# A change to a kernel

A Trainium2 kernel in raw Bass. Each change is traced through the code before it is run; then its result is given, and at the end why.

## The inputs

The reference program's inputs, by name, type and shape:

~~~text
x: float32 [4, 512, 256]
ctx_1024: float32 [4, 512, 256]
L0_ffn_rms_w: float32 [256]
L0_ffn_gate_w: float32 [8, 256]
L0_ffn_W1: float32 [8, 256, 1024]
L0_ffn_b1: float32 [8, 1024]
L0_ffn_W2: float32 [8, 1024, 256]
L0_ffn_b2: float32 [8, 256]
L1_xattn_Wq: float32 [256, 256]
L1_xattn_bq: float32 [256]
L1_xattn_Wk: float32 [256, 256]
L1_xattn_bk: float32 [256]
L1_xattn_Wv: float32 [256, 256]
L1_xattn_bv: float32 [256]
L1_xattn_Wo: float32 [256, 256]
L1_xattn_bo: float32 [256]
L1_ffn_gate_w: float32 [256, 8]
L1_ffn_w1: float32 [8, 256, 1024]
L1_ffn_w2: float32 [8, 1024, 256]
~~~

## The kernel

This version passes the check below. Parts that the changes do not touch are left out, as marked.

~~~python
from contextlib import ExitStack
import concourse.bass as bass
from concourse import mybir
ALU = mybir.AluOpType
ACT = mybir.ActivationFunctionType
AX = mybir.AxisListType
F32 = mybir.dt.float32
F32R = mybir.dt.float32r
BF16 = mybir.dt.bfloat16
I32 = mybir.dt.int32
U32 = mybir.dt.uint32
P = 128
B, T, D = 4, 512, 256
H, HD = 16, 16
E, F = 8, 1024
NT = B * T // P
TB = T // P
DC = D // P
FC = F // P
HG = 4
NG = H // HG
SLOTS = B * NG
STEPS = SLOTS * TB
VW = 32
PAIR = 2
HALF_P = P // 2
QK_ROWS = 3 * HD
BIAS_ROWS = 4
MAX_ROWS = 2 * PAIR
AHEAD = 8
# ... lines 31 to 50 left out
def rsqrt(dve, chain, y, x, tmp, scale, eps):
    v, u = tmp
    chain.link(dve.tensor_scalar(v, x, scale, eps, ALU.mult, ALU.add))
# ... lines 54 to 61 left out
def attention_schedule(layer):
# ... lines 63 to 74 left out
    if layer == 0:
        first = [("q", 0), ("q", 1)]
        q_at = {i: (-6, -4)[i % 2] if i < 4 else 16 * (i // 2) - (26, 22)[i % 2] for i in range(2, 2 * B)}
        for i, t in q_at.items():
            put(("q", i), t)
    else:
        first = [("qt", 0), ("qt", 1), ("q", 0), ("q", 1)]
        q_at = {i: (-7, -5)[i % 2] if i < 4 else 16 * (i // 2) - (30, 26)[i % 2] for i in range(2, 2 * B)}
        for i, t in q_at.items():
# ... lines 84 to 94 left out
    for jobs in pieces.values():
        jobs.sort(key=lambda job: -job[1])
    steps = range(-AHEAD, STEPS + 12)
    index = {}
    for job in first + [job for t in steps for pos in range(2) for job, n in pieces.get((t, pos), []) if n == 0]:
        index[job] = len(index)
    for jobs in ended.values():
        jobs.sort(key=lambda job: index[job])
    return first, pieces, ended, steps, index, q_at
def ring_schedule():
    place, owner = {}, []
    for t in range(-AHEAD, STEPS):
        for half in range(2):
            for kind, n in (("s", 2 * t + half), ("m", 2 * (t + AHEAD) + half)):
# ... lines 109 to 112 left out
def attention(nc, m, layer, dram):
    first, pieces, ended, steps, index, q_at = attention_schedule(layer)
# ... lines 115 to 119 left out
    NV = 2 if layer == 0 else B
    with ExitStack() as ctx:
# ... lines 122 to 125 left out
        ka = sb("ka", [P, 2, NG, PAIR, T], F32R)
        qa = sb("qa", [P, 2, NG, PAIR, T], F32R)
        probs = sb("probs", [P, 3, HG, T], F32)
        vaug = sb("vaug", [P, NV, TB, H, VW], F32)
        qx = sb("qx", [P, 2, DC, 2 * P], F32)
        qst = sb("qst", [P, 2, 2, DC, 2 * P], F32R)
        xn = sb("xn", [P, 2, 2, D], F32)
# ... lines 133 to 139 left out
        rstd = sb("rstd", [P, NT], F32)
        neg_mean = sb("neg_mean", [P, NT], F32)
        tmp = [sb(f"tmp{i}", [P, NT], F32) for i in range(2)]
        if layer == 0:
# ... lines 144 to 152 left out
            att = sb("att", [P, 2, TB, HG * HD], F32)
# ... lines 154 to 167 left out
        else:
            k_loaded = [[sem(f"k_loaded{i}{part}") for part in range(2)] for i in range(2)]
            v_full = sem("v_full")
# ... lines 171 to 179 left out
        xn_ready = sem("xn_ready")
        misc_full = sem("misc_full")
        misc_free = sem("misc_free")
        mx_full = sem("mx_full")
# ... lines 184 to 188 left out
        v_ready = sem("v_ready")
# ... lines 190 to 196 left out
        ring = m.ps_ring
# ... lines 198 to 203 left out
        def unit(kind, n):
            r = 2 * (place[kind, n] % 3)
            return ring[:, r:r + 2]
        def bank(job):
            return ring[:, index[job]] if layer == 1 and job in first else misc
        def groups(b, part):
            cut = 1 if b == 0 else 2
            return (0, cut) if part == 0 else (cut, NG)
        def store_keys(eng, b):
            for r, part in enumerate((0, 0, 1)):
                eng.dma_start(k_scr[b, r].rearrange(channels, p=P), kst[:, part].bitcast(F32)).then_inc(k_stored if b else k_first, 16)
        def store_queries(eng, i):
            b, j = i // 2, i % 2
            for r, part in enumerate((0, 1, 0)):
                eng.dma_start(q_scr[b, r, :, 2 * j * P:2 * (j + 1) * P].rearrange(channels, p=P), qst[:, j, part].bitcast(F32)).then_inc(q_stored[j] if b else q_first, 16)
        def keys_free(eng, b):
            if b == 1:
                eng.wait_ge(k_first, 48)
            elif b >= 2:
                eng.wait_ge(k_stored, 48 * (b - 1))
        def split_keys(eng, chain, b):
            keys_free(eng, b)
            chain.link(eng.tensor_copy(kst[:, 0], kf[:]))
            eng.tensor_tensor(kst[:, 1], kf[:], kst[:, 0].bitcast(F32), ALU.subtract).then_inc(k_ready, 1)
        def rotated_keys(eng, chain, b):
            eng.wait_ge(ctx_in[b % 2], 16 * n_ctx * (b // 2 + 1))
            if b:
                eng.wait_ge(k_ready, b)
            eng.tensor_tensor(kf[:], ctx_t[:, b % 2], cos_t[:].unsqueeze(1).to_broadcast([P, DC, T]), ALU.mult)
            eng.tensor_tensor(kf2[:, 0], ctx_t[:, b % 2, 1], sin_t[:], ALU.mult)
            chain.link(eng.tensor_tensor(kf2[:, 1], ctx_t[:, b % 2, 0], sin_t[:], ALU.mult))
            eng.tensor_tensor(kf[:, 0], kf[:, 0], kf2[:, 0], ALU.subtract)
            chain.link(eng.tensor_tensor(kf[:, 1], kf[:, 1], kf2[:, 1], ALU.add))
            split_keys(eng, chain, b)
        def split_queries(eng, chain, i):
            eng.wait_ge(misc_free, index["q", i] + 1)
            j = i % 2
            q = qx[:, j]
            if layer == 0:
                cos, sin = (z[:, 2 * P * j:2 * P * (j + 1)] for z in (cos_t, sin_t))
                eng.tensor_tensor(turn_a[:, j], q, cos.unsqueeze(1).to_broadcast([P, DC, 2 * P]), ALU.mult)
                eng.tensor_tensor(turn_b[:, j, 0], q[:, 1], sin, ALU.mult)
                chain.link(eng.tensor_tensor(turn_b[:, j, 1], q[:, 0], sin, ALU.mult))
                eng.tensor_tensor(q[:, 0], turn_a[:, j, 0], turn_b[:, j, 0], ALU.subtract)
                chain.link(eng.tensor_tensor(q[:, 1], turn_a[:, j, 1], turn_b[:, j, 1], ALU.add))
            if 2 <= i < 4:
                eng.wait_ge(q_first, 96)
            elif i >= 4:
                eng.wait_ge(q_stored[j], 48 * (i // 2 - 1))
            chain.link(eng.tensor_copy(qst[:, j, 0], q))
            eng.tensor_tensor(qst[:, j, 1], q, qst[:, j, 0].bitcast(F32), ALU.subtract).then_inc(q_ready, 1)
        with nc.Block() as block:
            @block.sync
            def _(sp):
                def load_ctx(b):
                    if b >= 2:
                        sp.wait_ge(k_ready, b - 1)
                        sp.wait_ge(v_ready, b - 1)
                    sp.dma_start(ctx_t[:, b % 2], dram["ctx_t"][b].rearrange("p (c t) -> p c t", c=DC)).then_inc(ctx_in[b % 2], 16)
                    sp.dma_start(ctx_v[:, b % 2], dram["ctx"][b].rearrange("p (j d) -> p j d", j=TB)).then_inc(ctx_in[b % 2], 16)
                def load_x(b):
                    sp.dma_start(x[:, TB * b:TB * (b + 1)], dram["x"][b].rearrange("p (j d) -> p j d", j=TB)).then_inc(x_in[b], 16)
                def load_y(b):
                    y = probs[:].rearrange("p a h t -> p (a h t)")[:, TB * D * b:TB * D * (b + 1)].rearrange("p (j d) -> p j d", j=TB)
                    sp.dma_start(y, dram["ys"][T * b:T * (b + 1)].rearrange("(j p) d -> p j d", p=P)).then_inc(x_in[b], 16)
                def rows_in_place(dst, scr, b, part, par):
                    g0, g1 = groups(b, part)
                    rows = slice(par * HALF_P, par * HALF_P + QK_ROWS)
                    cols = slice((par * HG * PAIR + PAIR * g0) * T, (par * HG * PAIR + PAIR * g1) * T)
                    return sp.dma_start(dst[rows, b % 2, g0:g1].rearrange("r g p t -> r (g p t)").bitcast(F32),
                                        scr[b].rearrange("r (d h) t -> (r d) (h t)", d=HD)[:, cols])
                def load_keys(b, part):
                    for par in range(2):
                        rows_in_place(ka, k_scr, b, part, par).then_inc(k_loaded[b % 2][part], 16)
                def load(b, part):
                    if part == 0:
                        if b == 0:
                            if layer == 0:
                                sp.wait_ge(k_first, 48)
                            sp.wait_ge(q_first, 96)
                        else:
                            if layer == 0:
                                sp.wait_ge(k_stored, 48 * b)
                            for j in range(2):
# ... lines 288 to 293 stand in the diff
                        rows_in_place(qa, q_scr, b, part, par).then_inc(loaded[part], 16)
                        if layer == 0:
                            rows_in_place(ka, k_scr, b, part, par).then_inc(loaded[part], 16)
                def load_max(s):
                    b, g = s // NG, s % NG
                    sp.wait_ge(misc_free, index["m", s] + 1)
                    if b >= 2:
                        sp.wait_ge(st_full, 8 * (s - 2 * NG + 1))
                    for par in range(2):
                        rows = slice(par * HALF_P + M_ROWS, par * HALF_P + S_ROWS)
                        sp.dma_start(qa[rows, b % 2, g].bitcast(F32),
                                     max_t[MAX_ROWS * par:MAX_ROWS * (par + 1), s % 2].bitcast(F32).unsqueeze(1).to_broadcast([MAX_ROWS, PAIR, T])).then_inc(max_in[s % 2], 16)
                if layer == 0:
                    load_x(0)
                    sp.dma_start(m.ident[:], dram["ident"]).then_inc(m.ident_in, 16)
                    sp.dma_start(ctx_t[:, 0], dram["ctx_t"][0].rearrange("p (c t) -> p c t", c=DC)).then_inc(ctx_in[0], 16)
                    sp.dma_start(cos_t[:], dram["cos_t"]).then_inc(consts_in, 16)
                    sp.dma_start(sin_t[:], dram["sin_t"]).then_inc(consts_in, 16)
                    sp.dma_start(ctx_v[:, 0], dram["ctx"][0].rearrange("p (j d) -> p j d", j=TB)).then_inc(ctx_in[0], 16)
                    for b in range(1, B):
                        load_x(b)
                    load_ctx(1)
                else:
                    load_y(0)
                    load_y(1)
                    load_keys(0, 0)
                    load_y(2)
                    load_y(3)
                    load_keys(0, 1)
                if layer == 0:
                    sp.wait_ge(k_ready, 1)
                    store_keys(sp, 0)
                sp.wait_ge(q_ready, 2)
                for i in range(2):
                    store_queries(sp, i)
                for part in range(2):
                    load(0, part)
                if layer == 1:
                    for part in range(2):
                        load_keys(1, part)
                for t in steps:
# ... lines 335 to 346 stand in the diff
                pool.memset(vaug[:, :, :, :, HD:HD + 1], 1.0)
                pool.memset(vaug[:, :, :, :, HD + 1:VW], 0.0).then_inc(vaug_set, 1)
                if layer == 0:
                    pool.wait_ge(x_in[0], 16)
                for par in range(2):
                    def constant_rows(dst, first, name):
                        rows = slice(par * HALF_P + first, par * HALF_P + first + 4)
                        src = (dram[name] if name == "k_select" else dram[name][par]).rearrange("r g p t -> r (g p t)")
                        pool.dma_start(dst[rows].rearrange("r f g p t -> r f (g p t)"),
                                       src.unsqueeze(1).to_broadcast([4, 2, NG * PAIR * T])).then_inc(rows_in, 16)
                    if layer == 0:
                        constant_rows(ka, QK_ROWS, "k_bias")
                        constant_rows(qa, QK_ROWS, "q_bias")
                    constant_rows(ka, M_ROWS, "k_select")
                def queries(i):
                    split_queries(pool, chain, i)
                    if i >= 2:
                        pool.wait_ge(q_ready, i + 1)
                        store_queries(pool, i)
                def keys(b):
                    rotated_keys(pool, chain, b)
                    if b:
                        pool.wait_ge(k_ready, b + 1)
                        store_keys(pool, b)
                def values(b):
                    if b >= 2:
                        pool.wait_ge(pv_done, 16 * (b - 1))
                    pool.wait_ge(vaug_set, 1)
                    pool.wait_ge(ctx_in[b % 2], 16 * n_ctx * (b // 2 + 1))
                    pool.tensor_copy(vaug[:, b % 2, :, :, 0:HD], ctx_v[:, b % 2].rearrange("p j (h d) -> p j h d", d=HD)).then_inc(v_ready, 1)
                if layer == 0:
                    pool.wait_ge(consts_in, 16 * n_const)
                    queries(0)
                    values(0)
                for t in steps:
                    if layer == 0:
                        for b in range(1, B):
                            if t == max(16 * b - 33, -AHEAD):
                                keys(b)
                            if t == 16 * b - 13:
                                values(b)
                    for pos in range(2):
                        for job in ended.get((t, pos), []):
                            if job[0] == "q":
                                queries(job[1])
                            if job[0] == "o" and layer == 0:
                                s = job[1]
                                b, g = s // NG, s % NG
                                pool.wait_ge(misc_free, index[job] + 1)
                                xs = x[:, TB * b:TB * (b + 1), g * HG * HD:(g + 1) * HG * HD]
                                pool.tensor_tensor(xs, xs, att[:, s % 2], ALU.add).then_inc(att_added, 1)
                    if layer == 1:
                        for b in range(B):
                            if t == max(16 * b - 12, -2):
                                pool.wait_ge(xn_ready, 4 * (b + 1))
                                pool.wait_ge(bo_ready, 1)
                                xs = x[:, TB * b:TB * (b + 1)]
                                pool.tensor_tensor(xs, xs, bo[:].unsqueeze(1).to_broadcast([P, TB, D]), ALU.add).then_inc(att_added, 1)
            @block.tensor
            def _(pe):
                def job_m(job, n):
                    s = job[1]
                    pe.wait_ge(neg_ready, s + 1)
                    for qt in range(TB):
                        ins = pe.transpose(misc[0:2 * MAX_ROWS, qt * P:(qt + 1) * P],
                                           neg_max[:, s % 2, qt].rearrange("p a c h -> p (a c h)").bitcast(F32), m.ident[:])
                    return ins
                def job_o(job, n):
                    s = job[1]
                    pe.wait_ge(out_copied, s + 1)
                    for qt in range(TB):
                        ins = pe.transpose(misc[:, qt * P:(qt + 1) * P], out_sb[:, s % 2, qt * P:(qt + 1) * P], m.ident[:])
                    return ins
                def job_xt(job, n):
                    i = job[1]
                    to = bank(job)
                    pe.wait_ge(xn_ready, 2 * (i + 1))
                    for c in range(DC):
                        for j in range(2):
                            ins = pe.transpose(to[:, (2 * c + j) * P:(2 * c + j + 1) * P], xn[:, i % 2, j, c * P:(c + 1) * P], m.ident[:])
# ... lines 427 to 434 left out
                def values(n):
                    b, half = n // 2, n % 2
                    if n >= 2:
                        pe.wait_ge(v_ready, n - 1)
                    for jj in range(2):
                        j = 2 * half + jj
                        for c in range(DC):
                            ins = pe.matmul(ring[:, 4 + n % 2, jj * D:(jj + 1) * D], ctx_t[:, b, c, j * P:(j + 1) * P], wv[:, c], start=(c == 0), stop=(c == DC - 1))
                    ins.then_inc(v_full, 1)
# ... lines 444 to 450 left out
                def job_at(job, n):
                    _, b, c = job
                    pe.wait_ge(misc_free, index["o", NG * b + NG - 1] + 1)
# ... lines 454 to 456 left out
                def job_a(job, jj):
                    _, b, half = job
                    qt = 2 * half + jj
# ... lines 460 to 478 left out
                def maxima_scores(n):
# ... lines 480 to 483 left out
                    b, g = s // NG, s % NG
                    for part in range(2):
                        if w == 0 and g == groups(b, part)[0]:
# ... lines 487 to 491 left out
                    to = take_unit("m", n)
                    for par in range(2):
                        rows = slice(par * HALF_P, par * HALF_P + M_ROWS)
                        ins = pe.matmul(to[:, par], qa[rows, b % 2, g, p, qt * P:(qt + 1) * P], ka[rows, b % 2, g, p], start=True, stop=True)
                    ins.then_inc(mx_full, 1)
                def scores(n):
                    if not 0 <= n < 2 * STEPS:
                        return
                    t, p = n // 2, n % 2
                    s, kc = t // TB, t % TB
                    b, g = s // NG, s % NG
                    if kc == 0 and p == 0:
                        pe.wait_ge(max_in[s % 2], 32 * (s // 2 + 1))
                    to = take_unit("s", n)
                    for par in range(2):
                        rows = slice(par * HALF_P, par * HALF_P + S_ROWS)
                        ins = pe.matmul(to[:, par], ka[rows, b % 2, g, p, kc * P:(kc + 1) * P], qa[rows, b % 2, g, p], start=True, stop=True)
                    ins.then_inc(st_full, 1)
                def weigh(t, half):
                    if not 0 <= t < STEPS:
                        return
                    s, kc = t // TB, t % TB
                    b, g = s // NG, s % NG
                    cols = slice(half * T // 2, (half + 1) * T // 2)
                    if half == 0:
                        pe.wait_ge(exp_done, 2 * t + 2)
                        if kc == 0:
                            pe.wait_ge(v_ready, b + 1 if layer == 0 else 2 * (b + 1))
                            if layer == 1:
                                pe.wait_ge(vaug_set, 1)
                            if s:
                                pe.wait_ge(out_copied, s)
                    for h in range(HG):
                        ins = pe.matmul(m.ps_out[VW * h:VW * (h + 1), cols], vaug[:, b % NV, kc, HG * g + h], probs[:, t % 3, h, cols],
                                        start=(kc == 0 and half == 0), stop=(kc == TB - 1 and half == 1), skip_group_check=True)
                    if half == 1:
                        ins.then_inc(pv_done, 1)
                pe.wait_ge(m.ident_in, 16)
                if layer == 1:
                    pe.wait_ge(m.a1_consts_in, 80)
                    for n in range(4):
                        values(n)
                for job in first:
                    for n in range(last_piece.get(job[0], 0) + 1):
                        piece(job, n)
                if layer == 1:
                    for n in range(4, 2 * B):
                        values(n)
                    bias_out()
                    keep_awake(24)
                    pe.wait_ge(misc_free, len(first))
                    pe.wait_ge(v_ready, 2 * B)
                    pe.wait_ge(bo_ready, 1)
                pe.wait_ge(rows_in, 16 * n_rows)
                for t in steps:
                    for half in range(2):
                        scores(2 * t + half)
                        maxima_scores(2 * (t + AHEAD) + half)
                        weigh(t - 1, half)
                        for job, n in pieces.get((t, half), []):
                            piece(job, n)
            @block.scalar
            def _(act):
                def act_job(job):
                    if job[0] in ("o", "a"):
                        return
                    act.wait_ge(misc_full, index[job] + 1)
                    if job[0] == "m":
                        s = job[1]
                        if s >= 2:
                            act.wait_ge(max_in[s % 2], 32 * (s // 2))
                        nc.scalar.copy(max_t[:, s % 2], misc[0:2 * MAX_ROWS]).then_inc(misc_free, 1)
                    elif job[0] == "qt":
                        nc.scalar.copy(xnt[:, job[1] % 2], bank(job)[:].rearrange("p (c t) -> p c t", c=DC)).then_inc(misc_free, 1)
                    elif job[0] == "q":
                        i = job[1]
                        if i >= 2:
                            act.wait_ge(q_ready, max(i - 1, 2))
                        src = bank(job)[:].rearrange("p (c t) -> p c t", c=DC)
                        if layer == 0:
                            nc.scalar.copy(qx[:, i % 2], src).then_inc(misc_free, 1)
                        else:
                            to = qst[:, i, 0] if i < 2 else qx[:, i % 2]
                            for o in range(DC):
                                ins = nc.scalar.activation(to[:, o], src[:, o], ACT.Identity, bias=bqk[:, 0, o:o + 1])
                            ins.then_inc(misc_free, 1)
                    elif job[0] == "at":
                        _, b, c = job
# ... lines 580 to 600 stand in the diff
                    act.wait_ge(vaug_set, 1)
                    for n in range(4):
# ... lines 603 to 618 stand in the diff
                            act.wait_ge(st_full, n + 1)
                            if t >= 3:
                                act.wait_ge(pv_done, t - 2)
                            nc.scalar.activation(probs[:, t % 3, 2 * half:2 * half + 2], unit("s", n), ACT.Exp, scale=HD ** -0.5).then_inc(exp_done, 1)
                        if half == 1 and t >= TB and t % TB == 0 and t // TB <= SLOTS:
                            s = t // TB - 1
                            if s >= 2:
                                act.wait_ge(misc_full, index["o", s - 2] + 1)
                            act.wait_ge(pv_done, TB * (s + 1))
                            nc.scalar.copy(out_sb[:, s % 2], m.ps_out[:]).then_inc(out_copied, 1)
                        for job in ended.get((t, half), []):
                            act_job(job)
            @block.vector
            def _(dve):
                chain = Counter(dve, dve_chain)
                def added(b):
                    dve.wait_ge(x_in[b], 16)
                    y = probs[:].rearrange("p a h t -> p (a h t)")
                    for i in range(TB * b, TB * (b + 1)):
                        ins = dve.scalar_tensor_tensor(x[:, i], y[:, D * i:D * (i + 1)], m.score[:, i:i + 1], x[:, i], ALU.mult, ALU.add)
                    chain.link(ins)
                def tile_stats(b0, b1):
                    tiles = range(TB * b0, TB * b1)
                    cols = slice(TB * b0, TB * b1)
                    for i in tiles:
                        if layer == 0:
                            dve.wait_ge(x_in[i // TB], 16)
                        ins = dve.bn_stats(stats[:, i], x[:, i])
                    chain.link(ins)
                    for i in tiles:
                        ins = dve.bn_aggr(mv[:, i], stats[:, i])
                    chain.link(ins)
                    rsqrt(dve, chain, rstd[:, cols], mv[:, cols, 1], [z[:, cols] for z in tmp], 1.0, LN_EPS)
                    dve.scalar_tensor_tensor(neg_mean[:, cols], mv[:, cols, 0], -1.0, rstd[:, cols], ALU.mult, ALU.mult).then_inc(stats_done, 1)
                def dve_job(job):
                    if job[0] not in ("o", "a"):
                        return
                    dve.wait_ge(misc_full, index[job] + 1)
                    if job[0] == "o":
                        s = job[1]
                        b, g = s // NG, s % NG
                        o = misc[:].rearrange("p (j h w) -> p j h w", j=TB, w=VW)
                        chain.link(dve.reciprocal(rden[:], o[:, :, :, HD]))
                        if layer == 0:
                            dst = att[:, s % 2].rearrange("p j (h d) -> p j h d", d=HD)
                            if s >= 2:
                                dve.wait_ge(att_added, s - 1)
                        else:
                            dst = att[:, :, g * HG * HD:(g + 1) * HG * HD].rearrange("p j (h d) -> p j h d", d=HD)
                        dve.tensor_tensor(dst, o[:, :, :, 0:HD], rden[:].unsqueeze(3).to_broadcast([P, TB, HG, HD]), ALU.mult).then_inc(misc_free, 1)
                    else:
                        _, b, half = job
                        if half == 0:
                            dve.wait_ge(att_added, b + 1)
                        xs = x[:, TB * b + 2 * half:TB * b + 2 * half + 2]
                        dve.tensor_tensor(xs, misc[:].rearrange("p (j d) -> p j d", j=2), xs, ALU.add).then_inc(misc_free, 1)
                def maxima(n):
                    if not 0 <= n < 2 * STEPS:
                        return
                    s, w = n // 8, n % 8
                    p, qt = w // TB, w % TB
                    dve.wait_ge(mx_full, n + 1)
                    dve.tensor_reduce(row_max[:, s % 3, qt, :, p], unit("m", n), AX.X, ALU.max).then_inc(mx_read, 1)
                    if w == 7:
                        dve.wait_ge(mx_read, n + 1)
                        if s >= 2:
                            dve.wait_ge(misc_full, index["m", s - 2] + 1)
                        src = row_max[:, s % 3]
                        chain.link(dve.tensor_scalar(neg_max[:, s % 2, :, :, 0], src, -1.0, None, ALU.mult))
                        dve.scalar_tensor_tensor(neg_max[:, s % 2, :, :, 1], src, -1.0, neg_max[:, s % 2, :, :, 0].bitcast(F32),
                                                 ALU.mult, ALU.subtract).then_inc(neg_ready, 1)
                if layer == 1:
                    added(0)
                tile_stats(0, 1)
                if layer == 0:
                    dve.wait_ge(consts_in, 16 * n_const)
                    rotated_keys(dve, chain, 0)
                    split_queries(dve, chain, 1)
                else:
                    added(1)
# ... lines 699 to 709 left out
                for t in steps:
                    for half in range(2):
                        maxima(2 * (t + AHEAD) + half)
                        for job in ended.get((t, half), []):
# ... lines 714 to 716 left out
def moe_top1(nc, m, dram):
# ... lines 718 to 724 left out
    with ExitStack() as ctx:
# ... lines 726 to 730 left out
        xn = sb("xn", [P, NT, D], F32)
# ... lines 732 to 736 left out
        steps = sb("steps", [P, NT], F32)
        before = sb("before", [P, E, E], F32)
# ... lines 739 to 745 left out
        rstd = sb("rstd", [P, NT], F32)
        neg_mean = sb("neg_mean", [P, NT], F32)
# ... lines 748 to 826 left out
        consts = ((rms_t, "rms_t"), (gate, "gate0"), (upper, "upper"), (tie, "tie"), (steps, "steps"), (before, "before"), (tile_no, "tile_no"), (lane_no, "lane_no"), (place, "place"))
        w1_cols = DC * F
        n_tiles = SEL_TILES
        with nc.Block() as block:
            @block.sync
            def _(sp):
                for dst, src in consts:
                    sp.dma_start(dst[:], dram[src]).then_inc(consts_in, 16)
                for b in range(B):
                    sp.wait_ge(xl_ready, TB * (b + 1))
                    sp.dma_start(dram["xl"][T * b:T * (b + 1)].rearrange("(j p) d -> p j d", p=P), xn[:, TB * b:TB * (b + 1)]).then_inc(xl_stored, 16)
# ... lines 838 to 870 left out
            def _(act):
                def load_ctx(b):
                    act.dma_start(m.ctx_t[:, b], dram["ctx_t"][b].rearrange("p (c t) -> p c t", c=DC)).then_inc(ctx_in[b], 16)
                def high(u):
                    act.wait_ge(k_full, u + 1)
                    nc.scalar.activation(kst[:, u // DC, 0, u % DC], key_bank(u), ACT.Identity, bias=m.bqk[:, 1, u % DC:u % DC + 1]).then_inc(k_high, 1)
                def low(u):
                    act.wait_ge(k_rest, u + 1)
                    nc.scalar.activation(kst[:, u // DC, 1, u % DC], key_bank(u), ACT.Identity, bias=m.bqk[:, 1, u % DC:u % DC + 1]).then_inc(k_low, 1)
# ... lines 880 to 882 left out
                nc.scalar.activation(minus[:], m.ident[:], ACT.Identity, scale=-1.0)
# ... lines 884 to 887 left out
                for i in range(NT):
                    if i == 0:
                        act.wait_ge(stats_done, 1)
                    nc.scalar.activation(xn[:, i], x[:, i], ACT.Identity, bias=neg_mean[:, i:i + 1], scale=rstd[:, i:i + 1]).then_inc(xl_ready, 1)
# ... lines 892 to 912 left out
                def turn_of_loop(it, ks=range(2)):
                    for k in ks:
# ... lines 915 to 917 left out
                        for half in range(2):
                            act.wait_ge(h_full, 2 * n + half + 1)
                            for q in range(4):
                                fc = 4 * half + q
                                nc.scalar.activation(hid[:, k, fc], m.ps_st[:, 2 * k + half, q * P:(q + 1) * P], ACT.Silu,
                                                     bias=wts[:, k, w1_cols + FC * D + fc:w1_cols + FC * D + fc + 1]).then_inc(hid_ready, 1)
# ... lines 924 to 926 left out
            def _(pe):
# ... lines 928 to 946 left out
                for r in range(NT // 2 + 2):
                    if r < NT // 2:
# ... lines 949 to 951 left out
                        for c in range(DC):
                            for j in range(2):
                                ins = pe.transpose(m.ps_st[:, r % 4, (2 * c + j) * P:(2 * c + j + 1) * P], xn[:, 2 * r + j, c * P:(c + 1) * P], m.ident[:])
# ... lines 955 to 1000 left out
                def turn_of_loop(it, ks=range(2)):
                    for k in ks:
# ... lines 1003 to 1005 left out
                        for half in range(2):
                            wait_from(pe, hid_ready, 8 * n - 12 + 4 * half)
                            for q in range(4):
                                fc = 4 * half + q
                                for c in range(DC):
                                    ins = pe.matmul(m.ps_st[:, 2 * k + half, q * P:(q + 1) * P], wts[:, k, c * F + fc * P:c * F + (fc + 1) * P], xst[:, k, c],
# ... lines 1012 to 1027 left out
            def _(dve):
# ... lines 1029 to 1036 left out
                rsqrt(dve, chain, rstd[:], mv[:, :, 1], [z[:] for z in tmp], 1.0 + RMS_EPS, LN_EPS * RMS_EPS)
                dve.scalar_tensor_tensor(neg_mean[:], mv[:, :, 0], -1.0, rstd[:], ALU.mult, ALU.mult).then_inc(stats_done, 1)
# ... lines 1039 to 1064 left out
                chain.link(dve.tensor_tensor(cmp[:], count[:].unsqueeze(2).to_broadcast([P, E, NT]), steps[:].unsqueeze(1).to_broadcast([P, E, NT]), ALU.is_gt))
# ... lines 1066 to 1110 left out
def moe_top_k(nc, m, dram):
    with ExitStack() as ctx:
# ... lines 1113 to 1122 left out
        xn = sb("xn", [P, NT, D], F32)
# ... lines 1124 to 1130 left out
        rstd = sb("rstd", [P, NT], F32)
# ... lines 1132 to 1156 left out
        xn_ready = sem("xn_ready")
# ... lines 1158 to 1190 left out
        with nc.Block() as block:
            @block.sync
            def _(sp):
# ... lines 1194 to 1203 left out
                for b in range(B):
                    sp.wait_ge(xn_ready, TB * (b + 1))
                    sp.dma_start(dram["xl"][b * T:(b + 1) * T].rearrange("(n p) d -> p n d", p=P), xn[:, TB * b:TB * (b + 1)]).then_inc(xn_stored, 16)
# ... lines 1207 to 1212 left out
                for b in range(B):
                    sp.wait_ge(last_added[b], 16)
                    sp.dma_start(xn[:, TB * b:TB * (b + 1)], dram["acc"][b * T:(b + 1) * T].rearrange("(j p) d -> p j d", p=P)).then_inc(sum_in[b], 16)
# ... lines 1216 to 1250 left out
            def _(act):
                def weights_high(e):
                    for part in range(2):
                        act.wait_ge(w_in[part], 16 * (e + 1))
                        cols = slice(part * HALF, (part + 1) * HALF)
                        nc.scalar.copy(wr[:, e % 2, 0, cols], wf[:, cols]).then_inc(w_hi[part], 1)
                for r in range(PAIRS):
# ... lines 1258 to 1260 left out
                    nc.scalar.copy(xnt[:, r % 4], m.ps_st[:, r % 4].rearrange("p (j c t) -> p j c t", j=2, c=DC)).then_inc(xt_copied, 1)
# ... lines 1262 to 1274 left out
            def _(pe):
# ... lines 1276 to 1279 left out
                for r in range(PAIRS + 1):
                    if r < PAIRS:
                        pe.wait_ge(xn_ready, 2 * r + 2)
                        if r >= 4:
                            pe.wait_ge(xt_copied, r - 3)
                        for j in range(2):
                            for c in range(DC):
                                ins = pe.transpose(m.ps_st[:, r % 4, (DC * j + c) * P:(DC * j + c + 1) * P], xn[:, 2 * r + j, c * P:(c + 1) * P], m.ident[:])
# ... lines 1288 to 1348 left out
            def _(dve):
# ... lines 1350 to 1356 left out
                rsqrt(dve, chain, rstd[:], mv[:, :, 1], [z[:] for z in tmp], 1.0, LN_EPS)
                for i in range(NT):
                    dve.tensor_scalar(xn[:, i], x[:, i], mv[:, i, 0:1], rstd[:, i:i + 1], ALU.subtract, ALU.mult).then_inc(xn_ready, 1)
# ... lines 1360 to 1425 left out
                for b in range(B):
# ... lines 1427 to 1429 left out
                    chain.link(dve.tensor_copy(half_b[:, b % 2], xn[:, TB * b:TB * (b + 1)]))
                    dve.tensor_tensor(x[:, TB * b:TB * (b + 1)], x[:, TB * b:TB * (b + 1)], half_b[:, b % 2], ALU.add).then_inc(out_ready, 1)
def setup(nc, ctx, dram):
# ... lines 1433 to 1438 left out
    m.ps_ring = ctx.enter_context(nc.psum_tensor("ps_ring", [P, 6, 512], F32))
# ... lines 1440 to 1454 left out
def shape_constants(np):
    f = np.float32
    inv = (f(1.0) / (f(10000.0) ** (np.arange(0, HD, 2, dtype=f) / f(HD)))).astype(f)
    angle = np.repeat(np.outer(inv, np.arange(T, dtype=f)).astype(f), P // (HD // 2), axis=0)
# ... lines 1459 to 1464 left out
    scaled = slopes * f(HD ** 0.5)
    bias = (scaled[:, None] * np.arange(T, dtype=f)[None]).reshape(NG, PAIR, 2, T).transpose(2, 0, 1, 3).astype(f)
    one = np.ones_like(bias)
    k_bias = np.ascontiguousarray(np.stack([*parts(bias), one, one], axis=1))
    q_bias = np.ascontiguousarray(np.stack([one, one, *parts(-bias)], axis=1))
    k_select = np.zeros((2, PAIR, NG, PAIR, T), f)
# ... lines 1471 to 1474 left out
    return {
        "cos_t": cos, "sin_t": sin,
        "ident": np.eye(P, dtype=f),
        "k_bias": k_bias, "q_bias": q_bias, "k_select": k_select.reshape(MAX_ROWS, NG, PAIR, T),
        "upper": np.triu(np.ones((P, P), f), 1),
        "tie": full(f(E) - e.astype(f)),
        "steps": full(P * np.arange(NT, dtype=f)),
# ... lines 1482 to 1488 left out
def laid_out(np, i):
    chunks = lambda w: np.ascontiguousarray(w.reshape(DC, P, -1).transpose(1, 0, 2))
    ctx = np.asarray(i["ctx_1024"])
    turned = np.arange(D).reshape(H // 2, 2, HD).transpose(2, 1, 0).reshape(D)
# ... lines 1493 to 1526 left out
~~~

## The check

Each version is built for the chip and then run in the instruction-level simulator with its race detector on. The run must end, and the outputs must be finite and agree with the reference within bounds. A version can fail by a data race, a semaphore race, a deadlock, NaN or inf, wrong values, a read of memory that it has not written, or a refusal by the build. The simulator fills memory that was never written with NaN and refuses most reads of bytes that still belong to an earlier tile.

## Change 1, to the kernel above

~~~diff
--- before.py
+++ after.py
@@ -288,6 +288,8 @@
                                 sp.wait_ge(q_stored[j], 48 * b)
                         if b >= 2:
                             sp.wait_ge(st_full, 8 * NG * (b - 1))
+                    elif b >= 2:
+                        sp.wait_ge(mx_full, 8 * (NG * (b - 1) + groups(b, part)[0]) + 1)
                     if layer == 1 and b >= 2:
                         load_keys(b, part)
                     for par in range(2):
@@ -335,12 +337,13 @@
                     for b in range(1, B):
                         if layer == 0 and b >= 2 and t == 16 * b - 38:
                             load_ctx(b)
-                        for part in range(2):
-                            if t == (2 if b == 1 else 16 * b - 14) + 2 * part:
-                                load(b, part)
                     for job in ended.get((t, 1), []):
                         if job[0] == "m":
                             load_max(job[1])
+                    for b in range(1, B):
+                        for part in range(2):
+                            if t == 16 * b - 15 + 4 * part:
+                                load(b, part)
             @block.gpsimd
             def _(pool):
                 chain = Counter(pool, pool_chain)
@@ -580,21 +583,20 @@
                         if b:
                             act.wait_ge(misc_full, index["a", b - 1, 1] + 1)
                         nc.scalar.copy(att_t[:, c], misc[:]).then_inc(misc_free, 1)
-                def normed(i):
+                def normed(i, j):
                     act.wait_ge(stats_done, (1 if i < 2 else 2) if layer == 0 else min(i // 2 + 1, 3))
                     if i >= 2:
                         act.wait_ge(misc_full, index[norm_kind, i - 2] + 1)
-                    for j in range(2):
-                        k = 2 * i + j
-                        to, of = xn[:, i % 2, j], x[:, k]
-                        if layer == 0:
-                            to = to.rearrange("p (d e h) -> p h e d", e=2, d=HD)
-                            of = of.rearrange("p (h e d) -> p h e d", e=2, d=HD)
-                        nc.scalar.activation(to, of, ACT.Identity, bias=neg_mean[:, k:k + 1], scale=rstd[:, k:k + 1]).then_inc(xn_ready, 1)
-                def values(n):
-                    b, half = n // 2, n % 2
-                    act.wait_ge(v_full, n + 1)
-                    nc.scalar.copy(vaug[:, b, 2 * half:2 * half + 2, :, 0:HD], ring[:, 4 + n % 2].rearrange("p (j h d) -> p j h d", j=2, d=HD)).then_inc(v_ready, 1)
+                    k = 2 * i + j
+                    to, of = xn[:, i % 2, j], x[:, k]
+                    if layer == 0:
+                        to = to.rearrange("p (d e h) -> p h e d", e=2, d=HD)
+                        of = of.rearrange("p (h e d) -> p h e d", e=2, d=HD)
+                    nc.scalar.activation(to, of, ACT.Identity, bias=neg_mean[:, k:k + 1], scale=rstd[:, k:k + 1]).then_inc(xn_ready, 1)
+            def values(n):
+                b, half = n // 2, n % 2
+                act.wait_ge(v_full, n + 1)
+                nc.scalar.copy(vaug[:, b, 2 * half:2 * half + 2, :, 0:HD], ring[:, 4 + n % 2].rearrange("p (j h d) -> p j h d", j=2, d=HD)).then_inc(v_ready, 1)
                 if layer == 1:
                     nc.scalar.activation(exp_first[:], m.ident[:, 0:1], ACT.Exp)
                     act.wait_ge(m.a1_consts_in, 80)
@@ -603,16 +605,18 @@
                         values(n)
                 for job in first:
                     if job == (norm_kind, 0):
-                        normed(0)
-                        normed(1)
+                        for i in range(2):
+                            for j in range(2):
+                                normed(i, j)
                     act_job(job)
                 if layer == 1:
                     for n in range(4, 2 * B):
                         values(n)
                 for t in steps:
                     for i in range(2, 2 * B):
-                        if t == max(q_at[i] - 3, steps[0]):
-                            normed(i)
+                        for j in range(2):
+                            if t == max(q_at[i] - 4 + j, steps[0]):
+                                normed(i, j)
                     for half in range(2):
                         n = 2 * t + half
                         if 0 <= t < STEPS:
~~~

### Trace

1. The diff, hunk by hunk.
   - `load(b, part)`, sync queue: a new `elif b >= 2` waits on `mx_full` before part 1. Touches the timing of writes to `qa`, `ka` and their semaphores `loaded[part]`, `k_loaded`.
   - Sync step loop: the `load(b, part)` calls move behind `load_max`, at `t == 16 * b - 15 + 4 * part`.
   - Scalar block: `normed(i)` becomes `normed(i, j)`, one activation per call into `xn[:, i % 2, j]`, incrementing `xn_ready`. The `def values(n):` after it is rewritten at a different indentation.
   - Scalar `first` loop: calls `normed(i, j)` for four pairs.
   - Scalar step loop: `normed(i, j)` at `max(q_at[i] - 4 + j, steps[0])`.

2. The new wait on `mx_full`. For b = 2, part 1, `groups(2, 1)` is (2, 4), so the target is 8 * (4 * 1 + 2) + 1 = 49. For b = 3 it is 8 * (8 + 2) + 1 = 81. Count 49 is reached by maxima n = 48, which the tensor loop issues at 2 * (t + 8) = 48, so t = 16. The load is due at t = 32 - 15 + 4 = 21. For b = 3, n = 80 falls at t = 32 and the load at t = 37. Does the wait need something queued behind it on sync? The b = 2 maxima start at s = 8, n = 64, t = 24, so n = 48 depends on the batch 1 loads, queued earlier. No cycle follows from this wait.

3. Overwriting `qa[..., b % 2, g0:g1]`. Batch 2 part 0 waits `st_full >= 8 * NG * 1 = 32`, the last scores matmul of batch 0 being n = 31. Part 1 follows part 0 on the same sync queue, so it is issued after that wait passed. Old readers of slot 0 are thus finished before either write. Maxima readers of batch 0 (n up to 31) precede those scores in tensor order; the Trainium skill's TensorE page states that matmuls start and complete in program order. This place closes.

4. The moved loads. New times are t = 1, 5 for b = 1; 17, 21 for b = 2; 33, 37 for b = 3. First consumers: s = 4 at t = 8, s = 6 at t = 16; s = 8 at t = 24, s = 10 at t = 32; s = 12 at t = 40, s = 14 at t = 48. Each load is issued ahead of its consumer. Part 0 of b = 2 also waits `q_stored[j] >= 96`; the layer 0 queries i = 4, 5 sit at 32 - 26 = 6 and 32 - 22 = 10, before t = 17. Putting `load_max` first could delay a load by the `misc_free` of an "m" job, if one ended at that step, a job that does not read the new batch. No fault appears in the printed lines.

5. `normed(i, j)` counts. In the `first` loop the pairs are (0,0), (0,1), (1,0), (1,1): four increments of `xn_ready`, as two calls of the old form gave. In layer 0, i = 2 has `q_at` = -6, so j = 0 at max(-10, -8) = -8 and j = 1 at max(-9, -8) = -8; i = 3 has -4, so -8 and -7. Order is (2,0), (2,1), (3,0), (3,1). i = 4 has 6: t = 2 and 3; i = 5 has 10: t = 6 and 7. Consumers wait `xn_ready >= 2 * (i + 1)`, so for i = 3 the eighth increment lands at -7. As text the counts match.

6. Which function holds those calls? `@block.scalar` and `def _(act):` stand at twelve spaces, and their body, for example `def act_job(job):`, at sixteen. The removed line is `                def values(n):` with sixteen spaces. The added line is `            def values(n):` with twelve. A line at twelve spaces closes `_(act)`. Its body then consists of `act_job`, `normed` and whatever printed definitions sit between them: definitions only.

7. Where do the remaining statements go? The added body line `                b, half = n // 2, n % 2` stands at sixteen, and so does the context line `                if layer == 1:`, with `                for job in first:` and `                for t in steps:` after it. All of them are therefore statements of the new `values(n)`, an undecorated function inside `with nc.Block()`, at the level of `def _(act):`. The next line at twelve spaces is `@block.vector`. The text is valid Python: names such as `act` and `normed`, unresolved inside `values`, would matter only on a call.

8. Is that `values` called from elsewhere? Its printed calls are inside its own body. The gpsimd block calls its own local `values(0)`, `values(b)`, and the tensor block its own local `values(n)`. So nothing runs it, in layer 0 or layer 1, and the scalar queue receives none of the `normed`, `act_job`, exponential or `out_copied` instructions.

9. Consequence in layer 0, the first attention call to need them. On gpsimd, `queries(0)` enters `split_queries`, whose first line is `eng.wait_ge(misc_free, index["q", 0] + 1)`; `first` is [("q", 0), ("q", 1)], so the target is 1. Printed incrementers of `misc_free` are `act_job`, now never called, and `dve_job` for "o" and "a". On vector, `split_queries(dve, chain, 1)` comes before its step loop and waits `misc_free >= 2`, so vector never reaches a `dve_job`. Neither wait can be met.

10. The other queues. `xn_ready` is incremented in the printed code only in `normed`, so `job_xt` waiting `xn_ready >= 2` never proceeds. `exp_done` likewise has its increment inside `values`, so `weigh` waiting for 2 would never pass. Sync gets past `k_ready >= 1`, since vector does `rotated_keys` for b = 0 first, stores keys, then stops at `sp.wait_ge(q_ready, 2)`, whose two increments stand behind the waits of step 9. Gpsimd, vector, tensor and sync all stop. Step 5's counts never come into play.

11. Does another failure come earlier? The work done before the stop (loads of `x`, `ctx_t`, constants, statistics, key rotation and store) is untouched by the diff and keeps its waits. No output is written before the stop, so wrong values have no path ahead of it. Space is unchanged, and no new operand form appears: the activation has the same operands as before.

12. Weighing. The moved loads and the new `mx_full` wait close. The dedent of `values` empties the scalar program on every schedule, and `misc_free` stays at 0 while gpsimd waits for 1 and vector for 2. The forecast is a hang, found by the simulator stopping.

Verdict before the run: it deadlocks (chance of passing: 3 in 100).

### Result

The version deadlocked.

~~~text
DeadlockException: Deadlock detected!
simulate(): machine quiescent with 32 timeline(s) still parked — deadlock:
  core 0 I-198: parked on SemWait { wait: SyncWait { sync_type: semaphore, id: 122, ant_name: Some("a0_misc_free"), wait_mode: sem_ge_imm, wait_value: Some(1), wait_reg: None }, receive_overhead_ns: 35 }
  core 0 I-2096: parked on SemWait { wait: SyncWait { sync_type: semaphore, id: 122, ant_name: Some("a0_misc_free"), wait_mode: sem_ge_imm, wait_value: Some(2), wait_reg: None }, receive_overhead_ns: 7 }
[cut]
~~~

## Trying a fix

Steps 6 to 9 found it: `            def values(n):` closes `_(act)`. In the cut message, I-198's value 1 on `a0_misc_free` matches gpsimd's `queries(0)`, and I-2096's value 2 matches vector's `split_queries(dve, chain, 1)`. A repair must put `values` back inside `_(act)`; no other printed definition has this slip.

~~~diff
--- before.py
+++ after.py
@@ -594,8 +594,8 @@
                         of = of.rearrange("p (h e d) -> p h e d", e=2, d=HD)
                     nc.scalar.activation(to, of, ACT.Identity, bias=neg_mean[:, k:k + 1], scale=rstd[:, k:k + 1]).then_inc(xn_ready, 1)
-            def values(n):
-                b, half = n // 2, n % 2
-                act.wait_ge(v_full, n + 1)
-                nc.scalar.copy(vaug[:, b, 2 * half:2 * half + 2, :, 0:HD], ring[:, 4 + n % 2].rearrange("p (j h d) -> p j h d", j=2, d=HD)).then_inc(v_ready, 1)
+                def values(n):
+                    b, half = n // 2, n % 2
+                    act.wait_ge(v_full, n + 1)
+                    nc.scalar.copy(vaug[:, b, 2 * half:2 * half + 2, :, 0:HD], ring[:, 4 + n % 2].rearrange("p (j h d) -> p j h d", j=2, d=HD)).then_inc(v_ready, 1)
                 if layer == 1:
                     nc.scalar.activation(exp_first[:], m.ident[:, 0:1], ACT.Exp)
~~~

With `values` nested in `_(act)` again, the `first` and `steps` loops issue on the scalar queue, so `misc_free` can reach 1 and 2. The moved loads and split `normed` calls now run for the first time. Their counts match, and the wait for 49 or 81 on `mx_full` orders each later part 1 increment of `loaded` behind the tensor wait on the earlier batch. The left-out waits remain the main risk, a small one. Chance of passing: 90 in 100.

The patched version passed the check.

The pass confirms that putting `values` back inside `_(act)` cures the hang, in the simulator; the patched version was not run on a chip. Nothing of the change is given up, and no other place needs mending. The moved loads, the `mx_full` wait and the split `normed` passed together, so none is proven alone. The forecast's tensor wait on `loaded` rests on left-out lines; `elif b >= 2` covers batches 2 and 3.

## Why change 1 failed

The rule that decides the case comes from the code and from Python's block structure: a wait whose increments are never issued cannot end, and a line at the column of `def _(act):` ends that function. Before the change, `def values(n):` stood at sixteen spaces with its body at twenty, which kept the statements after it in the scalar program. By the code, a chip would hang on the same waits; not run.

The trace in hindsight. The forecast of a deadlock was right. Steps 6 and 9 decided it, and both hold: one compares twelve with sixteen spaces, the other gives the two wait values that the run printed. Recounted and sound: the targets 49 and 81, load times 1, 5, 17, 21, 33 and 37, first consumers 8, 16, 24, 32, 40 and 48, and eight `xn_ready` increments by step -7.

Step 10 says too much where it finds `xn_ready` incremented in the printed code only in `normed`: that holds within `attention`, while `moe_top_k` increments its own semaphore of that name on vector. The parked tensor and sync queues of step 10 fit the code, but the cut message does not show them. The dispatch of `job_xt` and the left-out part of `attention_schedule` were not printed, so steps 4 and 10 lean on them in part. The patched version keeps the moved loads, the `mx_full` wait and the split `normed`, so its pass supports steps 2 to 5 in the simulator.

To carry over. When a change re-indents a helper inside an engine's block function, compare its column with the enclosing `def` and check which function owns every statement after it. Then look for waits whose only increments sat in those statements.
